# Routed-expert second matmul moved from fp32 to a split fp16 product, with w2 and the hidden activations held as high and low halves

A Trainium2 kernel in raw Bass, reviewed for correctness before it was run.

## The reference

~~~python
import numpy as np
import jax
import jax.numpy as jnp
def _softmax(x, axis=-1):
    return jax.nn.softmax(x, axis=axis)
def _gelu(x):
    return jax.nn.gelu(x, approximate=True)
def _silu(x):
    return jax.nn.silu(x)
def _sigmoid(x):
    return jax.nn.sigmoid(x)
def _layernorm(x, axis=-1, eps=1e-05):
    m = jnp.mean(x, axis=axis, keepdims=True)
    v = jnp.var(x, axis=axis, keepdims=True)
    return (x - m) / jnp.sqrt(v + eps)
def _scatter_add(tgt, idx, src, axis=0):
    return tgt.at[idx].add(src)
def _segment_sum(src, seg, n):
    return jax.ops.segment_sum(src, seg, n)
kernel_name = 'mk_audio_tower_d1_tok_aud1d512_r4_4b5a0a'
def setup_inputs(seed: int=0):
    np.random.seed(seed)
    _w = jnp.asarray
    def _rec_inputs():
        import jax
        import jax.numpy as jnp
        _rk = jax.random.key(seed)
        x = 0.000265968 + 1.00011 * jax.random.normal(jax.random.fold_in(_rk, 1), (16, 120000), jnp.float32)
        return x
    x = _rec_inputs()
    def _L0_tok_setup():
        import jax, jax.numpy as jnp
        import numpy as np
        FRAME_LENGTH = 256
        def _mdct_matrix(L2):
            L = L2 // 2
            n = np.arange(L2, dtype=np.float64) + 0.5
            k = np.pi / L * n[:L]
            n2 = n + L / 2
            z = np.sqrt(4.0 / L)
            W = z * np.cos(np.outer(n2, k))
            return jnp.asarray(W, dtype=jnp.float32)
        def _sine_window(L2):
            n = np.arange(L2, dtype=np.float64)
            return jnp.asarray(np.sin(np.pi * (n + 0.5) / L2), dtype=jnp.float32)
        key = jax.random.key(seed)
        x = jax.random.normal(key, (16, 262144), dtype=jnp.float32)
        return {'x': x}
    _L0_tok_all = _L0_tok_setup()
    _L0_tok_in = {k: v for k, v in _L0_tok_all.items() if k in ()}
    del _L0_tok_all
    def _L0_attn_setup():
        import jax, jax.numpy as jnp
        import numpy as np
        B, T, C, NB = (4, 1024, 128, 64)
        key = jax.random.key(seed)
        ks = jax.random.split(key, 6)
        s = 0.02
        return {'x': jax.random.normal(ks[0], (B, T, C), dtype=jnp.float32), 'basis': jax.random.normal(ks[1], (C, 2 * NB), dtype=jnp.float32), 'q_coeffs': jax.random.normal(ks[2], (C, 2 * NB), dtype=jnp.float32) * s, 'k_coeffs': jax.random.normal(ks[3], (C, 2 * NB), dtype=jnp.float32) * s, 'v_coeffs': jax.random.normal(ks[4], (C, 2 * NB), dtype=jnp.float32) * s, 'o_coeffs': jax.random.normal(ks[5], (C, 2 * NB), dtype=jnp.float32) * s, 'decay_logit': jnp.float32(3.0), 'out_scale': jnp.float32(0.1)}
    _L0_attn_all = _L0_attn_setup()
    _L0_attn_in = {k: v for k, v in _L0_attn_all.items() if k in ('basis', 'q_coeffs', 'k_coeffs', 'v_coeffs', 'o_coeffs', 'decay_logit', 'out_scale')}
    del _L0_attn_all
    def _L0_ffn_setup():
        import jax, jax.numpy as jnp
        import numpy as np
        DIM = 128
        HID = 256
        E = 8
        K = 2
        B, S = (4, 512)
        key = jax.random.key(seed)
        ks = jax.random.split(key, 10)
        sd = DIM ** (-0.5)
        sh = HID ** (-0.5)
        return {'x': jax.random.normal(ks[0], (B, S, DIM), dtype=jnp.float32), 'gate_w': jax.random.normal(ks[1], (E, DIM), dtype=jnp.float32) * sd, 'biases': jnp.zeros((E,), dtype=jnp.float32), 'w1': jax.random.normal(ks[2], (E, DIM, HID), dtype=jnp.float32) * sd, 'w3': jax.random.normal(ks[3], (E, DIM, HID), dtype=jnp.float32) * sd, 'w2': jax.random.normal(ks[4], (E, HID, DIM), dtype=jnp.float32) * sh, 'sw1': jax.random.normal(ks[5], (DIM, HID), dtype=jnp.float32) * sd, 'sw3': jax.random.normal(ks[6], (DIM, HID), dtype=jnp.float32) * sd, 'sw2': jax.random.normal(ks[7], (HID, DIM), dtype=jnp.float32) * sh}
    _L0_ffn_all = _L0_ffn_setup()
    _L0_ffn_in = {k: v for k, v in _L0_ffn_all.items() if k in ('gate_w', 'biases', 'w1', 'w3', 'w2', 'sw1', 'sw3', 'sw2')}
    del _L0_ffn_all
    return {'x': x, 'L0_attn_basis': _L0_attn_in['basis'], 'L0_attn_q_coeffs': _L0_attn_in['q_coeffs'], 'L0_attn_k_coeffs': _L0_attn_in['k_coeffs'], 'L0_attn_v_coeffs': _L0_attn_in['v_coeffs'], 'L0_attn_o_coeffs': _L0_attn_in['o_coeffs'], 'L0_attn_decay_logit': _L0_attn_in['decay_logit'], 'L0_attn_out_scale': _L0_attn_in['out_scale'], 'L0_ffn_gate_w': _L0_ffn_in['gate_w'], 'L0_ffn_biases': _L0_ffn_in['biases'], 'L0_ffn_w1': _L0_ffn_in['w1'], 'L0_ffn_w3': _L0_ffn_in['w3'], 'L0_ffn_w2': _L0_ffn_in['w2'], 'L0_ffn_sw1': _L0_ffn_in['sw1'], 'L0_ffn_sw3': _L0_ffn_in['sw3'], 'L0_ffn_sw2': _L0_ffn_in['sw2']}
def reference(x, L0_attn_basis, L0_attn_q_coeffs, L0_attn_k_coeffs, L0_attn_v_coeffs, L0_attn_o_coeffs, L0_attn_decay_logit, L0_attn_out_scale, L0_ffn_gate_w, L0_ffn_biases, L0_ffn_w1, L0_ffn_w3, L0_ffn_w2, L0_ffn_sw1, L0_ffn_sw3, L0_ffn_sw2):
    import jax
    import jax.numpy as jnp
    def _L0_tok_ref(x):
        import jax, jax.numpy as jnp
        import numpy as np
        FRAME_LENGTH = 256
        def _mdct_matrix(L2):
            L = L2 // 2
            n = np.arange(L2, dtype=np.float64) + 0.5
            k = np.pi / L * n[:L]
            n2 = n + L / 2
            z = np.sqrt(4.0 / L)
            W = z * np.cos(np.outer(n2, k))
            return jnp.asarray(W, dtype=jnp.float32)
        def _sine_window(L2):
            n = np.arange(L2, dtype=np.float64)
            return jnp.asarray(np.sin(np.pi * (n + 0.5) / L2), dtype=jnp.float32)
        L2 = FRAME_LENGTH
        hop = L2 // 2
        x = jnp.pad(x, ((0, 0), (0, hop)))
        x = jnp.pad(x, ((0, 0), (L2 // 2, (L2 - 1) // 2)))
        T = x.shape[-1]
        n_frames = (T - L2) // hop + 1
        idx = jnp.arange(n_frames)[:, None] * hop + jnp.arange(L2)[None, :]
        frames = x[:, idx]
        w = _sine_window(L2)
        W = _mdct_matrix(L2)
        return jnp.einsum('bfl,l,lk->bfk', frames, w, W)
    def _L0_attn_ref(x, basis, q_coeffs, k_coeffs, v_coeffs, o_coeffs, decay_logit, out_scale):
        import jax, jax.numpy as jnp
        import numpy as np
        B, T, C, NB = (4, 1024, 128, 64)
        dtype = x.dtype
        q_w = (basis @ q_coeffs.T).astype(dtype)
        k_w = (basis @ k_coeffs.T).astype(dtype)
        v_w = (basis @ v_coeffs.T).astype(dtype)
        o_w = (basis @ o_coeffs.T).astype(dtype)
        queries = x @ q_w
        keys = x @ k_w
        values = x @ v_w
        scores = jnp.einsum('btc,bsc->bts', queries, keys)
        decay = jax.nn.sigmoid(decay_logit)
        pos = jnp.arange(x.shape[1])
        diff = pos[None, :] - pos[:, None]
        expo = jnp.maximum(diff - 1, 0).astype(dtype)
        weights = jnp.where(diff > 0, jnp.power(decay.astype(dtype), expo), jnp.zeros((), dtype))
        scores = scores * weights[None, :, :]
        retrieved = jnp.einsum('bts,bsc->btc', scores, values)
        return retrieved @ o_w.T * out_scale.astype(dtype)
    def _L0_ffn_ref(x, gate_w, biases, w1, w3, w2, sw1, sw3, sw2):
        import jax, jax.numpy as jnp
        import numpy as np
        DIM = 128
        HID = 256
        E = 8
        K = 2
        B, S = (4, 512)
        Bb, Ss, D = x.shape
        xt = x.reshape(Bb * Ss, D)
        shared = jax.nn.silu(xt @ sw1) * (xt @ sw3) @ sw2
        scores = xt @ gate_w.T
        _, idx = jax.lax.top_k(scores + biases, K)
        topv, _ = jax.lax.top_k(scores, K)
        p = jax.nn.sigmoid(topv)
        p = p / jnp.sum(p, axis=-1, keepdims=True)
        h = jax.nn.silu(jnp.einsum('td,edh->eth', xt, w1)) * jnp.einsum('td,edh->eth', xt, w3)
        y = jnp.einsum('eth,ehd->etd', h, w2)
        onehot = jax.nn.one_hot(idx, E, dtype=xt.dtype)
        comb = jnp.einsum('tk,tke->te', p, onehot)
        out = jnp.einsum('te,etd->td', comb, y) + shared
        return out.reshape(Bb, Ss, D)
    h = _L0_tok_ref(x)
    h = h + _L0_attn_ref(_layernorm(h, axis=-1), L0_attn_basis, L0_attn_q_coeffs, L0_attn_k_coeffs, L0_attn_v_coeffs, L0_attn_o_coeffs, L0_attn_decay_logit, L0_attn_out_scale)
    h = h + _L0_ffn_ref(_layernorm(h, axis=-1), L0_ffn_gate_w, L0_ffn_biases, L0_ffn_w1, L0_ffn_w3, L0_ffn_w2, L0_ffn_sw1, L0_ffn_sw3, L0_ffn_sw2)
    return h
_drawn_inputs = setup_inputs
def setup_inputs(seed=0):
    import zlib
    import numpy as np
    out = dict(_drawn_inputs(seed))
    spreads = {'L0_ffn_biases': (0.0, 0.8)}
    factors = {'L0_ffn_gate_w': 8.0,
     'L0_ffn_w1': 8.0,
     'L0_ffn_w3': 8.0,
     'L0_ffn_w2': 8.0,
     'L0_ffn_sw1': 8.0,
     'L0_ffn_sw3': 8.0,
     'L0_ffn_sw2': 8.0}
    for name, (base, spread) in spreads.items():
        noise = np.random.default_rng([zlib.crc32(name.encode()), seed]).standard_normal(out[name].shape)
        drawn = base * np.exp(spread * noise) if base else spread * noise
        out[name] = jnp.asarray(drawn.astype(out[name].dtype))
    for name, factor in factors.items():
        out[name] = (out[name] * factor).astype(out[name].dtype)
    return out
~~~

## The kernel before

This version passed the check below.

Parts that the change does not touch are left out, as marked.

~~~python
from contextlib import ExitStack
import numpy as np
import concourse.bass as bass
from concourse import mybir
F32 = mybir.dt.float32
BF16 = mybir.dt.bfloat16
F16 = mybir.dt.float16
I32 = mybir.dt.int32
U32 = mybir.dt.uint32
ALU = mybir.AluOpType
ACT = mybir.ActivationFunctionType
AX = mybir.AxisListType
B = 16
SAMPLES = 120000
C = 128
FRAMES = 939
L = 120
TILES = 8
HT = TILES // 2
HTOK = HT * L
PTOK = TILES * L
REST = FRAMES - (TILES - 1) * L
CHUNKS = PTOK + 1
HID = 256
HC = HID // C
E = 8
BITS = 7
EPS = 1e-5
TOP = 2
P = 128
SUB = 2
R = SUB * P
ROW = C + 4
CAP = B * PTOK + R
EARLY = 10
GROUPS = (EARLY, B - EARLY)
GROUP_SLOTS = [(TOP * n * FRAMES + E * (R - 1)) // R for n in GROUPS]
SLOTS = sum(GROUP_SLOTS)
SPARE = max(n - -(-TOP * g * FRAMES // R) for n, g in zip(GROUP_SLOTS, GROUPS))
ROWS = E * CAP + SPARE * R
RING = 8
BACK = 4
YS = 4
BACK_TURN = -(-(GROUP_SLOTS[0] - 1) // RING) + 1
TURNS = SLOTS // RING
LEAD = 4
TABLE = -(-(SLOTS + LEAD) // 4) * 4 + 4
RESULTS = TOP * B * PTOK
NOWHERE = 1 << 20
def positive(n):
    return not isinstance(n, int) or n > 0
def cap(n, top):
    return min(n, top) if isinstance(n, int) else n
def audio_tower(nc, x_t, tok_ident, coefs_t, small, exp_bits, masks, route, tiles, sw13, sw2, w13, w2,
                routed, results, out):
    with ExitStack() as ctx:
        def sb(name, shape, dt=F32):
            return ctx.enter_context(nc.sbuf_tensor(name, shape, dt))
        def sem(name):
            return ctx.enter_context(nc.semaphore(name))
        wqk = sb("wqk", [C, C])
        wvo = sb("wvo", [C, C])
        small_s = sb("small_s", [C, 2 + 2 * E])
        gate_hl = sb("gate_hl", [C, 2, E], F16)
        w13_h = sb("w13_h", [C, E * 2 * HID], F16)
        w13_l = sb("w13_l", [C, E * 2 * HID], F16)
        w2_s = sb("w2_s", [C, E * HC * C])
        sw13_h = sb("sw13_h", [C, 2 * HID], F16)
        sw13_l = sb("sw13_l", [C, 2 * HID], F16)
        sw2_s = sb("sw2_s", [C, HC, C])
        tok_ident_s = sb("tok_ident_s", [C, 3, C])
        ident_h = sb("ident_h", [C, C], F16)
        powers = sb("powers", [C, BITS + 1])
        decay_rev = sb("decay_rev", [C, C])
        decay_len = sb("decay_len", [C, 1])
        masks_s = sb("masks_s", [L, 2 * L + 1])
        factor = sb("factor", [L, L + 1])
        mask = sb("mask", [L, L + 1])
        half_neg = sb("half_neg", [L, TILES])
# ... lines 80 to 140 left out
        region_s = route_s[:, 2 * TILES * TOP:2 * TILES * TOP + E]
        early_s = route_s[:, 2 * TILES * TOP + E:2 * TILES * TOP + E + B]
        fill_base_s = tiles_s[:, 0:E]
        tile_no_s = tiles_s[:, E:E + 2 * TABLE].rearrange("p (n t) -> p n t", n=2)
        coef = hid[0][:].rearrange("p a b -> p (a b)")[:, 0:5 * C].rearrange("p (n c) -> p n c", n=5)
        proj_t = hid[1][:].rearrange("p a b -> p (a b)")[:, 0:4 * C].rearrange("p (n c) -> p n c", n=4)
        bits_s = q_dec[0][0:L, 0:BITS * (L + 1)].rearrange("p (n c) -> p n c", n=BITS)
        xg = [(x_in[0], x_in[1], ret_t)[n // 3][:, n % 3 * SUB * ROW:(n % 3 + 1) * SUB * ROW].rearrange("p (j w) -> p j w", w=ROW)
              for n in range(RING)]
        y_s = [state[0][:, n * SUB:(n + 1) * SUB, :] for n in range(YS)]
        xg_t = [q_t[0][:, n * R:(n + 1) * R].bitcast(F16).rearrange("p (h r) -> p h r", h=2) for n in range(2)]
        gate_e = [buf[:, 0:HC * R] for buf in (q_t[1], q_dec[0])]
        hid_e = [buf[:, 0:HC * R].rearrange("p (c r) -> p c r", c=HC) for buf in (q_dec[1], xn_t[0])]
        high = [rows[u][:, 0, :, 0:C // 2].bitcast(F16) for u in range(2)]
        low = [rows[u][:, 0, :, C // 2:C].bitcast(F16) for u in range(2)]
        stage_w13 = resid[:, B - 4:B, :].rearrange("p b n -> p (b n)")
        stage_sw13 = resid[:, B - 5, 0:2 * HID]
        ranges = ((0, LEAD + GROUP_SLOTS[0]), (LEAD + GROUP_SLOTS[0], TABLE))
        slot_past, slot_sum = ([buf[0:1].rearrange("p a b -> p (a b)")[:, 0:(b - a) * E].rearrange("p (t e) -> p t e", e=E)
                                for buf, (a, b) in zip(bufs, ranges)] for bufs in (xn, xn_dec))
        slot_expert, slot_start = (prob[0][0:1, n * TABLE:(n + 1) * TABLE] for n in range(2))
        slot_row, slot_w = (prob[1][0:1, n * TABLE:(n + 1) * TABLE].bitcast(I32) for n in range(2))
        y_back = [[xn[0], xn[1]], [xn_dec[0], xn_dec[1]], [xn2[0], xn2[1]], [state[0], state[1]]]
        ps = [ctx.enter_context(nc.psum_tensor(f"bank{i}", [C, 512], F32)) for i in range(8)]
        P_H, P_TR, P_QR, P_G, P_O, P_A1, P_A3, P_S = ps
        P_T, P_E1, P_E3, P_Y = (ps[0], ps[5]), (ps[1], ps[2]), (ps[3], ps[6]), (ps[4], ps[7])
        P_TR16 = P_TR[:].bitcast(F16)
        w_loaded, late_loaded = sem("w_loaded"), sem("late_loaded")
        proj_psum, proj_saved = sem("proj_psum"), sem("proj_saved")
        fold_psum, fold_saved = sem("fold_psum"), sem("fold_saved")
# ... lines 171 to 191 left out
        y_psum, y_added = sem("y_psum"), sem("y_added")
        xn2_copied, ids_ready = sem("xn2_copied"), sem("ids_ready")
        chosen_ready, place_psum, place_read, dst_ready = sem("chosen_ready"), sem("place_psum"), sem("place_read"), sem("dst_ready")
        rows_zeroed, filler_ready = sem("rows_zeroed"), sem("filler_ready")
        rows_sent = [sem(f"rows_sent{u}") for u in range(2)]
        filler_sent, count_psum, table_step, table_ready, fill_row_ready = sem("filler_sent"), sem("count_psum"), sem("table_step"), sem("table_ready"), sem("fill_row_ready")
        share_sig, share_step, share_ready = sem("share_sig"), sem("share_step"), sem("share_ready")
        weights_high, weights_split, ident_ready = sem("weights_high"), sem("weights_split"), sem("ident_ready")
        high_ready, low_ready = sem("high_ready"), sem("low_ready")
        xg_loaded = [sem(f"xg_loaded{n}") for n in range(RING)]
        y_sent = [sem(f"y_sent{n}") for n in range(RING)]
        xg_t_psum, xg_t_ready, e1_psum, e3_psum, gate_e_ready = sem("xg_t_psum"), sem("xg_t_ready"), sem("e1_psum"), sem("e3_psum"), sem("gate_e_ready")
        hid_e_ready, ye_psum, ye_saved = sem("hid_e_ready"), sem("ye_psum"), sem("ye_saved")
        y_loaded = [sem(f"y_loaded{u}") for u in range(BACK)]
        first_added, both_added = sem("first_added"), sem("both_added")
        out_stored = sem("out_stored")
        HALVES = (1, 0)
        SPLITS = 5
        LOADS = 5
        LATE_LOADS = 6
        block = ctx.enter_context(nc.Block())
        def stages(it, pair, u):
            def stage(lag):
                n = it - lag
                if isinstance(n, int) and not 0 <= n < B:
                    return None
                return n, (u - lag) % 2, pair + (u - lag) // 2
            return [stage(lag) for lag in range(5)]
        def last_batch(b):
            return isinstance(b, int) and b >= B - 2
        def steps(eng, step):
# ... lines 223 to 229 left out
        def slots(it, turn, n):
# ... lines 231 to 235 left out
            return [slot(lag) for lag in range(3)]
        def slot_steps(eng, step, add_early=None):
            for it in range(RING):
                step(it, 0, it)
# ... lines 240 to 251 left out
            for it in range(TURNS * RING, SLOTS + 2):
                step(it, it // RING, it % RING)
        def table_entries(engine, table, at, count, most):
            return nc.values_load_multi_w_load_instructions(
                table[0:1, bass.ds(at, count)], engines=[engine], min_val=0, max_val=most,
                skip_runtime_bounds_check_because="the tables are sums of clamped counts, which stay in the range")[1]
        def store(eng, b):
            eng.wait_ge(both_added, b + 1)
            eng.dma_start(out[b, 0:(TILES - 1) * L, :].rearrange("(j p) d -> p j d", p=L),
                          resid[0:L, b, 0:(TILES - 1) * C].rearrange("p (j d) -> p j d", d=C)).then_inc(out_stored, 16)
            eng.dma_start(out[b, (TILES - 1) * L:FRAMES, :],
                          resid[0:REST, b, (TILES - 1) * C:TILES * C]).then_inc(out_stored, 16)
        @block.sync
        def _(sp):
            for to, src in ((small_s[:], small), (bits_s, exp_bits), (masks_s[:], masks)):
                sp.dma_start(to, src).then_inc(w_loaded, 16)
            def step(it, pair, u):
                s1 = stages(it, pair, u)[0]
# ... lines 270 to 289 left out
            def slot_step(it, turn, n):
                s1 = slots(it, turn, n)[0]
                if s1:
# ... lines 293 to 296 left out
                    if positive(used):
                        sp.wait_ge(y_sent[v], 16 * SUB * used)
                    sp.dma_start(xg[v], routed[bass.ds(row, R), :].rearrange("(j p) w -> p j w", p=P)).then_inc(xg_loaded[v], 16)
            full = (TILES - 1) * L
            def load_back(b, u, wait):
# ... lines 302 to 324 left out
        def _(pool):
# ... lines 326 to 342 left out
            def step(it, pair, u):
                s1, _, s3, _, s5 = stages(it, pair, u)
                def send_rows(b, v, used, slices):
                    for n in slices:
                        j, k = n // TOP, n % TOP
                        nc.gpsimd.indirect_dma_start(routed, bass.IndirectOffsetOnAxis(dst[v][:, n:n + 1], 0),
                                                     rows[v][:, k, j, :], None, bounds_check=ROWS - 1,
                                                     oob_is_err=False).then_inc(rows_sent[v], 16)
                if s5:
                    b = s5[0]
# ... lines 353 to 359 left out
                if s3:
                    b = s3[0]
                    pool.wait_ge(mean2_done, b + 1)
                    pool.sem_inc(passed_pool, 1)
                    nc.gpsimd.tensor_scalar(ve2[:], mv2[:, :, 1], EPS, None, ALU.add).then_inc(ve2_done, 1)
                    pool.wait_ge(ve2_done, b + 1)
                    nc.gpsimd.tensor_tensor(rstd2[:], ve2[:], half_neg[:], ALU.pow).then_inc(rstd2_ready, 1)
                if s5:
                    send_rows(*s5, range(10, 14))
                if s1:
                    b = s1[0]
                    pool.wait_ge(mean_done, b + 1)
                    pool.sem_inc(passed_pool, 1)
                    nc.gpsimd.tensor_scalar(neg_mean[:], mv1[:, :, 0], -1.0, None, ALU.mult).then_inc(ve1_done, 1)
                    nc.gpsimd.tensor_scalar(ve1[:], mv1[:, :, 1], EPS, None, ALU.add).then_inc(ve1_done, 1)
                    if positive(b):
                        pool.wait_ge(xn_ready, b)
                    pool.wait_ge(ve1_done, 2 * b + 2)
                    nc.gpsimd.tensor_tensor(rstd1[:], ve1[:], half_neg[:], ALU.pow).then_inc(rstd1_ready, 1)
                    pool.wait_ge(rstd1_ready, b + 1)
                    nc.gpsimd.tensor_tensor(shift1[:], neg_mean[:], rstd1[:], ALU.mult).then_inc(shift1_ready, 1)
                if s5:
                    send_rows(*s5, range(14, TOP * TILES))
            steps(pool, step)
            def slot_step(it, turn, n):
                s3 = slots(it, turn, n)[2]
                if s3:
                    t, v, used = s3
                    pool.wait_ge(ye_saved, t + 1)
                    pool.sem_inc(passed_pool, 1)
                    for j in range(SUB):
                        nc.gpsimd.indirect_dma_start(results, bass.IndirectOffsetOnAxis(xg[v][:, j, C:C + 1].bitcast(I32), 0),
                                                     y_s[v % YS][:, j, :], None, bounds_check=RESULTS - 1,
                                                     oob_is_err=False).then_inc(y_sent[v], 16)
            slot_steps(pool, slot_step)
        @block.scalar
        def _(act):
            for to, src in ((coef, coefs_t), (tok_ident_s[:], tok_ident)):
                act.dma_start(to, src).then_inc(w_loaded, 16)
            for to, src in ((route_s[:], route), (tiles_s[:], tiles), (stage_sw13, sw13), (sw2_s[:], sw2)):
                act.dma_start(to, src).then_inc(late_loaded, 16)
            act.wait_ge(w_loaded, 16 * LOADS)
            for to, src in ((stage_w13, w13), (w2_s[:], w2)):
                act.dma_start(to, src).then_inc(late_loaded, 16)
            nc.scalar.activation(powers[:, 0:1], scal[:, 0:1], ACT.Sigmoid).then_inc(dsig_ready, 1)
            act.wait_ge(proj_psum, 1)
            nc.scalar.copy(ident_h[:], ident_s).then_inc(ident_ready, 1)
            nc.scalar.copy(proj_t, P_H[:].rearrange("p (n c) -> p n c", n=4)).then_inc(proj_saved, 1)
            act.wait_ge(fold_psum, 1)
            nc.scalar.copy(wqk[:], P_TR[:, 0:C]).then_inc(fold_saved, 1)
            nc.scalar.activation(wvo[:], P_TR[:, C:2 * C], ACT.Copy, scale=scal[:, 1:2]).then_inc(fold_saved, 1)
            def high_weights(n):
                if n == 0:
                    act.wait_ge(late_loaded, 16 * LATE_LOADS)
                    nc.scalar.copy(gate_hl[:, 0, :], gate_s).then_inc(weights_high, 1)
                    nc.scalar.copy(sw13_h[:], stage_sw13).then_inc(weights_high, 1)
                else:
                    part = slice((n - 1) * TILES * C, n * TILES * C)
                    nc.scalar.copy(w13_h[:, part], stage_w13[:, part]).then_inc(weights_high, 1)
            def step(it, pair, u):
                s1, s2, s3, s4, _ = stages(it, pair, u)
                def save_h(b, o):
                    if isinstance(b, int) and b == 5:
                        act.wait_ge(weights_split, SPLITS)
                    act.wait_ge(h_psum, 2 * b + o + 1)
                    nc.scalar.copy(resid[0:L, b, o * 512:(o + 1) * 512], P_H[0:L, :]).then_inc(h_saved, 1)
                def save_xn_t(b, v, used, o):
                    hf = HALVES[o]
                    act.wait_ge(xn_t_psum, 2 * b + o + 1)
                    if positive(2 * b - 2):
                        act.wait_ge(s_psum, 2 * b - 2)
                    nc.scalar.copy(xn_t[v][:, hf * HTOK:(hf + 1) * HTOK], P_S[:, 0:HTOK]).then_inc(xn_t_ready, 1)
                def save_ret(b, o):
                    hf = HALVES[o]
                    act.wait_ge(r_psum, 2 * b + o + 1)
                    if positive(2 * b):
                        act.wait_ge(o_psum, 2 * b)
                    nc.scalar.copy(ret_t[:, hf * HTOK:(hf + 1) * HTOK], P_QR[:, 0:HTOK]).then_inc(ret_ready, 1)
                def save_q(b, v, used, o):
                    hf = HALVES[o]
                    act.wait_ge(q_psum, 2 * b + o + 1)
                    if positive(2 * b - 2):
                        act.wait_ge(q_dec_ready, 2 * b - 2)
                    nc.scalar.copy(q_t[v][:, hf * HTOK:(hf + 1) * HTOK], P_QR[:, 0:HTOK]).then_inc(q_ready, 1)
                def save_xn2_t(b, z, used, o):
                    hf = HALVES[o]
                    act.wait_ge(xn2_t_psum, 2 * b + o + 1)
                    if positive(b):
                        act.wait_ge(a3_psum, 2 * HC * b)
                        act.wait_ge(gate_psum, b)
                    nc.scalar.copy(xn2_t[:, hf], P_TR16[:, 0:2 * HTOK].rearrange("p (h t) -> p h t", h=2)).then_inc(xn2_t_ready, 1)
                def gates(b, n):
                    act.wait_ge(a1_psum, 2 * HC * b + n + 1)
                    if positive(2 * HC * b + n):
                        act.wait_ge(hid_ready, 2 * HC * b + n)
                    nc.scalar.activation(gated[:], P_A1[:, 0:HTOK], ACT.Silu).then_inc(gated_ready, 1)
                def high_half(b, z, used):
                    act.wait_ge(xn2_ready, b + 1)
                    if positive(used):
                        act.wait_ge(rows_sent[z], 16 * TOP * TILES * used)
                    nc.scalar.copy(high[z], xn2[z][:]).then_inc(high_ready, 1)
                def second_rows(b, z, used):
                    act.wait_ge(low_ready, b + 1)
                    nc.scalar.copy(rows[z][:, 1, :, 0:C].bitcast(F16), rows[z][:, 0, :, 0:C].bitcast(F16)).then_inc(xn2_copied, 1)
                def norm1(b, v, used):
                    act.wait_ge(shift1_ready, b + 1)
# ... lines 466 to 527 left out
            def slot_step(it, turn, n):
                s1, s2, _ = slots(it, turn, n)
                if s1:
                    t, v, used = s1
                    act.wait_ge(xg_t_psum, t + 1)
                    if positive(t - 1):
                        act.wait_ge(e3_psum, t - 1)
                    nc.scalar.copy(xg_t[v % 2], P_T[v % 2][:].bitcast(F16)[:, 0:2 * R].rearrange("p (h r) -> p h r", h=2)).then_inc(xg_t_ready, 1)
                if s2:
                    t, v, used = s2
                    act.wait_ge(e1_psum, t + 1)
                    if positive(t - 1):
                        act.wait_ge(hid_e_ready, t - 1)
                    nc.scalar.activation(gate_e[v % 2], P_E1[v % 2][:], ACT.Silu).then_inc(gate_e_ready, 1)
            slot_steps(act, slot_step)
            with act.Fori(EARLY - 2, B) as b:
                store(act, b)
            act.wait_ge(out_stored, 32 * B)
        @block.vector
        def _(dve):
            dve.wait_ge(dsig_ready, 1)
            nstep = 0
            for n in range(BITS - 1):
                nc.vector.tensor_tensor(powers[:, n + 1:n + 2], powers[:, n:n + 1], powers[:, n:n + 1], ALU.mult).then_inc(pw_step, 1)
                nstep += 1
                dve.wait_ge(pw_step, nstep)
            nc.vector.memset(decay_rev[:, C - 1:C], 1.0).then_inc(pw_step, 1)
            nstep += 1
            for n in range(BITS):
                dve.wait_ge(pw_step, nstep)
                w = 2 ** n
                nc.vector.tensor_scalar(decay_rev[:, C - 2 * w:C - w], decay_rev[:, C - w:C], powers[:, n:n + 1], None, ALU.mult).then_inc(pw_step, 1)
                nstep += 1
            dve.wait_ge(pw_step, nstep)
# ... lines 562 to 564 left out
            for n in range(BITS):
                dve.wait_ge(mask_step, m)
                nc.vector.tensor_scalar(factor[:], bits_s[:, n, :], -1.0, 1.0, ALU.mult, ALU.add).then_inc(mask_step, 1)
                dve.wait_ge(mask_step, m + 1)
                nc.vector.scalar_tensor_tensor(out=factor[:], in0=bits_s[:, n, :], scalar=powers[0:L, n:n + 1],
                                               in1=factor[:], op0=ALU.mult, op1=ALU.max).then_inc(mask_step, 1)
                dve.wait_ge(mask_step, m + 2)
                last = nc.vector.tensor_tensor(mask[:], mask[:], factor[:], ALU.mult)
# ... lines 573 to 575 left out
            dve.wait_ge(pw_step, nstep + 1)
            nc.vector.tensor_scalar(factor[:, 0:1], mask[:, 0:1], 1.0, None, ALU.mult).then_inc(consts_ready, 1)
            dve.wait_ge(iota_set, 5)
            dve.wait_ge(filler_ready, 3)
            nc.vector.tensor_copy(before_s[:], before_f).then_inc(consts_ready, 1)
            def means(b, src, stats, done, aggregated, mv):
                dve.sem_inc(passed_dve, 1)
                for t in range(TILES):
                    last = nc.vector.bn_stats(stats[:, t, :], src[:, t * C:(t + 1) * C])
                last.then_inc(done, 1)
                dve.wait_ge(done, b + 1)
                dve.sem_inc(passed_dve, 1)
                for t in range(TILES):
                    last = nc.vector.bn_aggr(mv[:, t, :], stats[:, t, :])
                last.then_inc(aggregated, 1)
            def low_weights(n):
                dve.wait_ge(weights_high, n + 2)
                if n == 0:
                    nc.vector.tensor_tensor(gate_hl[:, 1, :], gate_s, gate_hl[:, 0, :], ALU.subtract)
                    nc.vector.tensor_tensor(sw13_l[:], stage_sw13, sw13_h[:], ALU.subtract).then_inc(weights_split, 1)
                else:
                    part = slice((n - 1) * TILES * C, n * TILES * C)
                    nc.vector.tensor_tensor(w13_l[:, part], stage_w13[:, part], w13_h[:, part], ALU.subtract).then_inc(weights_split, 1)
            def step(it, pair, u):
                s1, s2, s3, s4, s5 = stages(it, pair, u)
                def hidden(b, n):
                    o, hc = n // HC, n % HC
                    g = 2 * HC * b + n
                    dve.wait_ge(gated_ready, g + 1)
                    dve.wait_ge(a3_psum, g + 1)
                    if positive(2 * b + o - 1):
                        dve.wait_ge(y_psum, 2 * b + o - 1)
                    nc.vector.tensor_tensor(hid[o][:, hc, :], gated[:], P_A3[:, 0:HTOK], ALU.mult).then_inc(hid_ready, 1)
                def add_half(b, o, bank, made, added):
                    hf = HALVES[o]
                    dve.wait_ge(made, 2 * b + o + 1)
                    part = resid[0:L, b, hf * 512:(hf + 1) * 512]
                    nc.vector.tensor_tensor(part, bank[0:L, :], part, ALU.add).then_inc(added, 1)
                def decay_queries(b, v, o):
                    cols = slice(HALVES[o] * HTOK, (HALVES[o] + 1) * HTOK)
# ... lines 616 to 618 left out
                    nc.vector.tensor_tensor(q_dec[v][:, cols].rearrange("p (j t) -> p j t", t=L),
                                            q_t[v][:, cols].rearrange("p (j t) -> p j t", t=L),
                                            decay_rev[:, C - L:C].unsqueeze(1).to_broadcast([C, HT, L]),
                                            ALU.mult).then_inc(q_dec_ready, 1)
                def mask_scores(b, v, o):
                    cols = slice(HALVES[o] * HTOK, (HALVES[o] + 1) * HTOK)
                    dve.wait_ge(s_psum, 2 * b + o + 1)
                    nc.vector.tensor_tensor(prob[v][:, cols].rearrange("p (j t) -> p j t", t=L),
                                            P_S[0:L, 0:HTOK].rearrange("p (j t) -> p j t", t=L),
                                            mask[:, 1:L + 1].unsqueeze(1).to_broadcast([L, HT, L]),
                                            ALU.mult).then_inc(prob_ready, 1)
                def states(b, v, o):
                    dve.wait_ge(g_psum, 2 * b + o + 1)
                    for n, c in enumerate((3, 2, 1) if o else (7, 6, 5, 4)):
                        part = P_G[:, n * C:(n + 1) * C]
                        if c == TILES - 1:
                            nc.vector.tensor_copy(state[v][:, c - 1, :], part).then_inc(state_step, 1)
                        else:
                            dve.wait_ge(state_step, 7 * b + (7 - c))
                            nc.vector.scalar_tensor_tensor(out=state[v][:, c - 1, :], in0=state[v][:, c, :],
                                                           scalar=decay_len[:, 0:1], in1=part,
                                                           op0=ALU.mult, op1=ALU.add).then_inc(state_step, 1)
                def send_places(b, z, used):
                    dve.wait_ge(place_psum, b + 1)
# ... lines 643 to 650 left out
                    nc.vector.tensor_tensor(chosen_place[:].rearrange("p (j k) e -> p j k e", k=TOP), chosen[:],
                                            place[:].unsqueeze(2).to_broadcast([L, TILES, TOP, E]), ALU.mult).then_inc(place_step, 1)
                    dve.wait_ge(place_step, 4 * b + 3)
                    nc.vector.tensor_reduce(place_sum[:], chosen_place[:], AX.X, ALU.add).then_inc(place_step, 1)
# ... lines 655 to 658 left out
                    ids = rows[z][:, :, :, C:C + 1].rearrange("p k j o -> p k (j o)").bitcast(I32)
                    nc.vector.tensor_scalar(ids, ids, 2.0 * TOP * PTOK, None, ALU.add).then_inc(ids_ready, 1)
                    dve.wait_ge(share_sig, b + 1)
                    nc.vector.tensor_reduce(share_sum[:], top_sig[:].rearrange("p (j k) -> p j k", k=TOP), AX.X, ALU.add).then_inc(share_step, 1)
# ... lines 663 to 665 left out
                    nc.vector.tensor_tensor(rows[z][:, :, :, C + 1:C + 2].rearrange("p k j o -> p k (j o)"),
                                            top_sig[:].rearrange("p (j k) -> p k j", k=TOP),
                                            share_sum[:].unsqueeze(1).to_broadcast([L, TOP, TILES]), ALU.mult).then_inc(share_ready, 1)
                def low_half(b, z, used):
                    dve.wait_ge(high_ready, b + 1)
                    nc.vector.tensor_tensor(low[z], xn2[z][:], high[z], ALU.subtract).then_inc(low_ready, 1)
                def read_scores(b):
                    if isinstance(b, int) and b == 0:
# ... lines 674 to 772 left out
            dve.wait_ge(table_step, 2)
            nc.vector.tensor_tensor(counts[:, 1, 0:E], P_O[0:1, 0:E], counts[:, 0, 0:E], ALU.subtract).then_inc(table_step, 1)
            dve.wait_ge(table_step, 3)
            nc.vector.tensor_scalar(count_i[:], counts[:, :, 0:E], R - 1.0, None, ALU.add).then_inc(table_step, 1)
            dve.wait_ge(table_step, 4)
            nc.vector.tensor_scalar(tiles_i[:], count_i[:], R.bit_length() - 1, None, ALU.logical_shift_right).then_inc(table_step, 1)
            dve.wait_ge(table_step, 5)
            nc.vector.tensor_copy(tiles_f[:], tiles_i[:]).then_inc(table_step, 1)
            dve.wait_ge(table_step, 6)
            nc.vector.tensor_scalar(row_weight[:], tiles_f[:], -float(R), float(CAP), ALU.mult, ALU.add).then_inc(table_step, 1)
            dve.wait_ge(table_step, 7)
            for more, op in ((counts[:, 0, 1:E + 1], ALU.add), (counts[:, 0, 0:E], ALU.subtract)):
                nc.vector.tensor_tensor(row_weight[:, 1, :], row_weight[:, 1, :], more, op).then_inc(table_step, 1)
                dve.wait_ge(table_step, 8 if op == ALU.add else 9)
            for g in range(2):
                nc.vector.tensor_tensor_scan(tiles_end[:, g, :], ones_e[:], tiles_f[:, g, :], 0.0, ALU.mult, ALU.add).then_inc(table_step, 1)
            dve.wait_ge(xn_dec_ready, B)
            dve.wait_ge(r_psum, 2 * B)
            step_no = 11
            for g, (a, b) in enumerate(ranges):
# ... lines 793 to 795 left out
                dve.wait_ge(table_step, step_no + 1)
                nc.vector.tensor_tensor(slot_sum[g], slot_past[g], row_weight[:, g, :].unsqueeze(1).to_broadcast([1, b - a, E]), ALU.mult).then_inc(table_step, 1)
                nc.vector.tensor_reduce(slot_expert[:, a:b], slot_past[g], AX.X, ALU.add).then_inc(table_step, 1)
                dve.wait_ge(table_step, step_no + 3)
# ... lines 800 to 805 left out
                last.then_inc(table_step, 1)
                step_no += 5
            dve.wait_ge(table_step, step_no)
            dve.sem_inc(table_ready, 1)
            def slot_step(it, turn, n):
                _, s2, s3 = slots(it, turn, n)
                if s2:
                    t, v, used = s2
                    dve.wait_ge(gate_e_ready, t + 1)
                    dve.wait_ge(e3_psum, t + 1)
                    if positive(t - 1):
                        dve.wait_ge(ye_psum, t - 1)
                    nc.vector.tensor_tensor(hid_e[v % 2], gate_e[v % 2].rearrange("p (c r) -> p c r", c=HC),
                                            P_E3[v % 2][:].rearrange("p (c r) -> p c r", c=HC), ALU.mult).then_inc(hid_e_ready, 1)
                if s3:
                    t, v, used = s3
                    dve.wait_ge(ye_psum, t + 1)
                    if v >= YS:
                        dve.wait_ge(y_sent[v - YS], 16 * SUB * (used + 1))
                    elif positive(used):
                        dve.wait_ge(y_sent[v + RING - YS], 16 * SUB * used)
                    for j in range(SUB):
                        last = nc.vector.tensor_scalar(y_s[v % YS][:, j, :], P_Y[v % 2][:, j * C:(j + 1) * C],
                                                       xg[v][:, j, C + 1:C + 2], None, ALU.mult)
                    last.then_inc(ye_saved, 1)
            def add_back(b, u, used):
                dve.wait_ge(y_loaded[u], 64 * used + 64)
                for k in range(TOP):
                    if k:
                        dve.wait_ge(first_added, b + 1)
                    for rows_of, tiles in ((L, slice(0, TILES - 1)), (REST, slice(TILES - 1, TILES))):
                        part = resid[0:rows_of, b, tiles.start * C:tiles.stop * C].rearrange("p (j c) -> p j c", c=C)
                        last = nc.vector.tensor_tensor(part, y_back[u][k][0:rows_of, tiles, :], part, ALU.add)
                    last.then_inc(both_added if k else first_added, 1)
            def add_early(b, turn, n):
                if n in (3, 7):
                    u = n // 4
                    add_back(b + u, u, turn)
# ... lines 844 to 847 left out
        def _(pe):
            pe.wait_ge(w_loaded, 16 * LOADS)
            def split_product(to, w_high, w_low, x):
                nc.tensor.matmul(to, w_high, x[:, 0, :], start=True, stop=False)
                nc.tensor.matmul(to, w_high, x[:, 1, :], start=False, stop=False)
# ... lines 853 to 857 left out
            nc.tensor.matmul(P_TR[:, 0:C], proj_t[:, 0, :], proj_t[:, 1, :], start=True, stop=True)
            nc.tensor.matmul(P_TR[:, C:2 * C], proj_t[:, 2, :], proj_t[:, 3, :], start=True, stop=True).then_inc(fold_psum, 1)
            pe.wait_ge(fold_saved, 2)
            def step(it, pair, u):
# ... lines 862 to 900 left out
                def queries(b, v, used, o):
# ... lines 902 to 906 left out
                    cols = slice(HALVES[o] * HTOK, (HALVES[o] + 1) * HTOK)
                    nc.tensor.matmul(P_QR[:, 0:HTOK], wqk[:], xn_t[v][:, cols], start=True, stop=True).then_inc(q_psum, 1)
                def project(b, o):
                    pe.wait_ge(ret_ready, 2 * b + o + 1)
# ... lines 911 to 1045 left out
            nc.tensor.matmul(P_O[:, 0:E], ones_s[:], taken[:], start=True, stop=True)
            nc.tensor.matmul(P_O[:, E:2 * E], ones_s[:], taken_early[:], start=True, stop=True).then_inc(count_psum, 1)
            pe.wait_ge(table_ready, 1)
            expert = []
            def slot_step(it, turn, n):
# ... lines 1051 to 1061 left out
                if s2:
                    t, v, used = s2
                    pe.wait_ge(xg_t_ready, t + 1)
                    if not s3 and positive(t - 1):
                        pe.wait_ge(hid_e_ready, t - 1)
                    pe.sem_inc(passed_pe, 1)
                    for bank, made, w in ((P_E1, e1_psum, 0), (P_E3, e3_psum, HID)):
                        for hc in range(HC):
                            at = bass.ds(expert[n % 4 + 3] * 2 + (w + hc * C), C)
                            last = split_product(bank[v % 2][:, hc * R:(hc + 1) * R], w13_h[:, at], w13_l[:, at], xg_t[v % 2])
                        last.then_inc(made, 1)
                if s3:
                    t, v, used = s3
                    pe.wait_ge(hid_e_ready, t + 1)
                    if not s2 and positive(t - 1):
                        pe.wait_ge(ye_saved, t - 1)
                    for j in range(SUB):
                        for hc in range(HC):
                            at = bass.ds(expert[n % 4 + 2] + hc * C, C)
                            last = nc.tensor.matmul(P_Y[v % 2][:, j * C:(j + 1) * C], hid_e[v % 2][:, hc, j * P:(j + 1) * P],
                                                    w2_s[:, at], start=(hc == 0), stop=(hc == HC - 1))
                    last.then_inc(ye_psum, 1)
            slot_steps(pe, slot_step)
def constants():
    n = np.arange(2 * C, dtype=np.float64) + 0.5
    cosine = np.float32(np.sqrt(4.0 / C) * np.cos(np.outer(n + C / 2, np.pi / C * n[:C]))).astype(np.float64)
    window = np.float32(np.sin(np.pi * n / (2 * C))).astype(np.float64)
    w_tok = (window[:, None] * cosine).astype(np.float32).reshape(2, C, C).transpose(1, 0, 2)
    s, t = np.arange(L)[:, None], np.arange(-1, L)[None, :]
    expo = np.maximum(s - t - 1, 0)
    bits = (expo[:, None, :] >> np.arange(BITS)[None, :, None] & 1).astype(np.float32)
    pad = np.zeros((L, TILES, TOP), np.float32)
    pad[REST:, TILES - 1, :] = 1
# ... lines 1095 to 1104 left out
def kernel(x, L0_attn_basis, L0_attn_q_coeffs, L0_attn_k_coeffs, L0_attn_v_coeffs, L0_attn_o_coeffs,
# ... lines 1106 to 1131 left out
    args = [nc.dram_tensor(n, arrays[n].shape, mybir.dt.from_np(arrays[n].dtype), kind="ExternalInput").ap() for n in names]
    out = nc.dram_tensor("out", (B, FRAMES, C), F32, kind="ExternalOutput").ap()
    routed = nc.dram_tensor("routed", (ROWS, ROW), F32, kind="Internal").ap()
    results = nc.dram_tensor("results", (RESULTS, C), F32, kind="Internal").ap()
# ... lines 1136 to 1139 left out
~~~

## The change

The down projection of the routed experts ran as fp32 matmuls of `hid_e` against `w2_s`. The change replaces each one by three fp16 matmuls, high·high, high·low and low·high, which keep nearly fp32 accuracy at the fp16 rate. The weights are staged in not-yet-used `resid` rows and split beside w13. In each slot ScalarE makes the high half of the hidden activations and VectorE the low half. The hidden values are divided by `HID_SCALE` to stay well inside fp16 range, and the factor is restored when the result leaves PSUM.

~~~diff
--- before.py
+++ after.py
@@ -38,8 +38,9 @@
 SLOTS = sum(GROUP_SLOTS)
 SPARE = max(n - -(-TOP * g * FRAMES // R) for n, g in zip(GROUP_SLOTS, GROUPS))
 ROWS = E * CAP + SPARE * R
 RING = 8
+HID_SCALE = 16.0
 BACK = 4
 YS = 4
 BACK_TURN = -(-(GROUP_SLOTS[0] - 1) // RING) + 1
 TURNS = SLOTS // RING
@@ -63,9 +64,10 @@
         small_s = sb("small_s", [C, 2 + 2 * E])
         gate_hl = sb("gate_hl", [C, 2, E], F16)
         w13_h = sb("w13_h", [C, E * 2 * HID], F16)
         w13_l = sb("w13_l", [C, E * 2 * HID], F16)
-        w2_s = sb("w2_s", [C, E * HC * C])
+        w2_h = sb("w2_h", [C, E * HC * C], F16)
+        w2_l = sb("w2_l", [C, E * HC * C], F16)
         sw13_h = sb("sw13_h", [C, 2 * HID], F16)
         sw13_l = sb("sw13_l", [C, 2 * HID], F16)
         sw2_s = sb("sw2_s", [C, HC, C])
         tok_ident_s = sb("tok_ident_s", [C, 3, C])
@@ -149,13 +151,15 @@
               for n in range(RING)]
         y_s = [state[0][:, n * SUB:(n + 1) * SUB, :] for n in range(YS)]
         xg_t = [q_t[0][:, n * R:(n + 1) * R].bitcast(F16).rearrange("p (h r) -> p h r", h=2) for n in range(2)]
         gate_e = [buf[:, 0:HC * R] for buf in (q_t[1], q_dec[0])]
-        hid_e = [buf[:, 0:HC * R].rearrange("p (c r) -> p c r", c=HC) for buf in (q_dec[1], xn_t[0])]
+        hid_e = q_dec[1][:, 0:HC * R]
+        hid_h, hid_l = ([buf[:, n * HC * R // 2:(n + 1) * HC * R // 2].bitcast(F16) for n in range(2)] for buf in (xn_t[0], xn_t[1]))
         high = [rows[u][:, 0, :, 0:C // 2].bitcast(F16) for u in range(2)]
         low = [rows[u][:, 0, :, C // 2:C].bitcast(F16) for u in range(2)]
         stage_w13 = resid[:, B - 4:B, :].rearrange("p b n -> p (b n)")
         stage_sw13 = resid[:, B - 5, 0:2 * HID]
+        stage_w2 = resid[:, B - 7:B - 5, :].rearrange("p b n -> p (b n)")
         ranges = ((0, LEAD + GROUP_SLOTS[0]), (LEAD + GROUP_SLOTS[0], TABLE))
         slot_past, slot_sum = ([buf[0:1].rearrange("p a b -> p (a b)")[:, 0:(b - a) * E].rearrange("p (t e) -> p t e", e=E)
                                 for buf, (a, b) in zip(bufs, ranges)] for bufs in (xn, xn_dec))
         slot_expert, slot_start = (prob[0][0:1, n * TABLE:(n + 1) * TABLE] for n in range(2))
@@ -200,14 +204,16 @@
         high_ready, low_ready = sem("high_ready"), sem("low_ready")
         xg_loaded = [sem(f"xg_loaded{n}") for n in range(RING)]
         y_sent = [sem(f"y_sent{n}") for n in range(RING)]
         xg_t_psum, xg_t_ready, e1_psum, e3_psum, gate_e_ready = sem("xg_t_psum"), sem("xg_t_ready"), sem("e1_psum"), sem("e3_psum"), sem("gate_e_ready")
-        hid_e_ready, ye_psum, ye_saved = sem("hid_e_ready"), sem("ye_psum"), sem("ye_saved")
+        hid_e_ready, hid_h_ready, hid_l_ready = sem("hid_e_ready"), sem("hid_h_ready"), sem("hid_l_ready")
+        ye_psum, ye_saved = sem("ye_psum"), sem("ye_saved")
         y_loaded = [sem(f"y_loaded{u}") for u in range(BACK)]
         first_added, both_added = sem("first_added"), sem("both_added")
         out_stored = sem("out_stored")
         HALVES = (1, 0)
         SPLITS = 5
+        QUARTER = E * HC * C // (SPLITS - 1)
         LOADS = 5
         LATE_LOADS = 6
         block = ctx.enter_context(nc.Block())
         def stages(it, pair, u):
@@ -398,9 +404,9 @@
                 act.dma_start(to, src).then_inc(w_loaded, 16)
             for to, src in ((route_s[:], route), (tiles_s[:], tiles), (stage_sw13, sw13), (sw2_s[:], sw2)):
                 act.dma_start(to, src).then_inc(late_loaded, 16)
             act.wait_ge(w_loaded, 16 * LOADS)
-            for to, src in ((stage_w13, w13), (w2_s[:], w2)):
+            for to, src in ((stage_w13, w13), (stage_w2, w2)):
                 act.dma_start(to, src).then_inc(late_loaded, 16)
             nc.scalar.activation(powers[:, 0:1], scal[:, 0:1], ACT.Sigmoid).then_inc(dsig_ready, 1)
             act.wait_ge(proj_psum, 1)
             nc.scalar.copy(ident_h[:], ident_s).then_inc(ident_ready, 1)
@@ -414,9 +420,11 @@
                     nc.scalar.copy(gate_hl[:, 0, :], gate_s).then_inc(weights_high, 1)
                     nc.scalar.copy(sw13_h[:], stage_sw13).then_inc(weights_high, 1)
                 else:
                     part = slice((n - 1) * TILES * C, n * TILES * C)
-                    nc.scalar.copy(w13_h[:, part], stage_w13[:, part]).then_inc(weights_high, 1)
+                    nc.scalar.copy(w13_h[:, part], stage_w13[:, part])
+                    part = slice((n - 1) * QUARTER, n * QUARTER)
+                    nc.scalar.copy(w2_h[:, part], stage_w2[:, part]).then_inc(weights_high, 1)
             def step(it, pair, u):
                 s1, s2, s3, s4, _ = stages(it, pair, u)
                 def save_h(b, o):
                     if isinstance(b, int) and b == 5:
@@ -538,8 +546,10 @@
                     act.wait_ge(e1_psum, t + 1)
                     if positive(t - 1):
                         act.wait_ge(hid_e_ready, t - 1)
                     nc.scalar.activation(gate_e[v % 2], P_E1[v % 2][:], ACT.Silu).then_inc(gate_e_ready, 1)
+                    act.wait_ge(hid_e_ready, t + 1)
+                    nc.scalar.copy(hid_h[v % 2], hid_e).then_inc(hid_h_ready, 1)
             slot_steps(act, slot_step)
             with act.Fori(EARLY - 2, B) as b:
                 store(act, b)
             act.wait_ge(out_stored, 32 * B)
@@ -594,9 +604,11 @@
                     nc.vector.tensor_tensor(gate_hl[:, 1, :], gate_s, gate_hl[:, 0, :], ALU.subtract)
                     nc.vector.tensor_tensor(sw13_l[:], stage_sw13, sw13_h[:], ALU.subtract).then_inc(weights_split, 1)
                 else:
                     part = slice((n - 1) * TILES * C, n * TILES * C)
-                    nc.vector.tensor_tensor(w13_l[:, part], stage_w13[:, part], w13_h[:, part], ALU.subtract).then_inc(weights_split, 1)
+                    nc.vector.tensor_tensor(w13_l[:, part], stage_w13[:, part], w13_h[:, part], ALU.subtract)
+                    part = slice((n - 1) * QUARTER, n * QUARTER)
+                    nc.vector.tensor_tensor(w2_l[:, part], stage_w2[:, part], w2_h[:, part], ALU.subtract).then_inc(weights_split, 1)
             def step(it, pair, u):
                 s1, s2, s3, s4, s5 = stages(it, pair, u)
                 def hidden(b, n):
                     o, hc = n // HC, n % HC
@@ -814,10 +826,10 @@
                     dve.wait_ge(gate_e_ready, t + 1)
                     dve.wait_ge(e3_psum, t + 1)
                     if positive(t - 1):
                         dve.wait_ge(ye_psum, t - 1)
-                    nc.vector.tensor_tensor(hid_e[v % 2], gate_e[v % 2].rearrange("p (c r) -> p c r", c=HC),
-                                            P_E3[v % 2][:].rearrange("p (c r) -> p c r", c=HC), ALU.mult).then_inc(hid_e_ready, 1)
+                    nc.vector.scalar_tensor_tensor(out=hid_e, in0=gate_e[v % 2], scalar=1 / HID_SCALE, in1=P_E3[v % 2][:],
+                                                   op0=ALU.mult, op1=ALU.mult).then_inc(hid_e_ready, 1)
                 if s3:
                     t, v, used = s3
                     dve.wait_ge(ye_psum, t + 1)
                     if v >= YS:
@@ -825,10 +837,14 @@
                     elif positive(used):
                         dve.wait_ge(y_sent[v + RING - YS], 16 * SUB * used)
                     for j in range(SUB):
                         last = nc.vector.tensor_scalar(y_s[v % YS][:, j, :], P_Y[v % 2][:, j * C:(j + 1) * C],
-                                                       xg[v][:, j, C + 1:C + 2], None, ALU.mult)
+                                                       xg[v][:, j, C + 1:C + 2], HID_SCALE, ALU.mult, ALU.mult)
                     last.then_inc(ye_saved, 1)
+                if s2:
+                    t, v, used = s2
+                    dve.wait_ge(hid_h_ready, t + 1)
+                    nc.vector.tensor_tensor(hid_l[v % 2], hid_e, hid_h[v % 2], ALU.subtract).then_inc(hid_l_ready, 1)
             def add_back(b, u, used):
                 dve.wait_ge(y_loaded[u], 64 * used + 64)
                 for k in range(TOP):
                     if k:
@@ -1071,16 +1087,19 @@
                             last = split_product(bank[v % 2][:, hc * R:(hc + 1) * R], w13_h[:, at], w13_l[:, at], xg_t[v % 2])
                         last.then_inc(made, 1)
                 if s3:
                     t, v, used = s3
-                    pe.wait_ge(hid_e_ready, t + 1)
+                    pe.wait_ge(hid_l_ready, t + 1)
                     if not s2 and positive(t - 1):
                         pe.wait_ge(ye_saved, t - 1)
                     for j in range(SUB):
                         for hc in range(HC):
                             at = bass.ds(expert[n % 4 + 2] + hc * C, C)
-                            last = nc.tensor.matmul(P_Y[v % 2][:, j * C:(j + 1) * C], hid_e[v % 2][:, hc, j * P:(j + 1) * P],
-                                                    w2_s[:, at], start=(hc == 0), stop=(hc == HC - 1))
+                            units = slice(hc * R + j * P, hc * R + (j + 1) * P)
+                            to = P_Y[v % 2][:, j * C:(j + 1) * C]
+                            nc.tensor.matmul(to, hid_h[v % 2][:, units], w2_h[:, at], start=(hc == 0), stop=False)
+                            nc.tensor.matmul(to, hid_h[v % 2][:, units], w2_l[:, at], start=False, stop=False)
+                            last = nc.tensor.matmul(to, hid_l[v % 2][:, units], w2_h[:, at], start=False, stop=(hc == HC - 1))
                     last.then_inc(ye_psum, 1)
             slot_steps(pe, slot_step)
 def constants():
     n = np.arange(2 * C, dtype=np.float64) + 0.5
~~~

## The check

The check is the build for the chip, then a run in the instruction-level simulator with its race detector on. The run must end, and the outputs must be finite and agree with the reference within bounds. The ways it can end:

A. it passes
B. a data race: two accesses to the same memory (SBUF, PSUM or DRAM) that nothing orders, a PSUM bank conflict among them
C. a semaphore race: a wait that different increments can meet, or an increment or clear that is not ordered with a wait and can change what the wait sees
D. deadlock or hang: instructions wait on each other for ever, whether the build finds the cycle, the simulator stops, or the run times out
E. NaN or inf turns up in an output or on the way
F. wrong values: finite, but they differ from the reference by more than the check allows
G. a read of memory that was never written or still holds another tile's data, or an access out of bounds
H. the build refuses the kernel: no space, an operand or instruction that the hardware rules do not allow, or a check of the builder such as low-precision accumulation
I. the chip stops the program with an error

## The review, before the run

**Single `hid_e` buffer (least trusted).** `hid_e` was double-buffered and is now only `q_dec[1][:, 0:512]`.
- VectorE writes it for slot t. ScalarE reads it after `act.wait_ge(hid_e_ready, t + 1)`. VectorE reads it again for `hid_l` after `dve.wait_ge(hid_h_ready, t + 1)`.
- The write for t+1 follows in the next trip. ScalarE's read is finished by then, because VectorE has already waited for `hid_h_ready` ≥ t+1.
- VectorE's own read in `hid_l(t)` is ordered against the t+1 write only by program order. The waits on `gate_e_ready`, `e3_psum` and `ye_psum` (≥ t) do not depend on `hid_l(t)`.
- This is a read followed by a write in one in-order queue. The documented same-engine hazard is read after write. The read-after-write here is closed through `hid_e_ready` → ScalarE → `hid_h_ready`. A detector that wants a semaphore even for same-engine write-after-read would object here.

**`hid_h`, `hid_l` reuse.**
- Each has two halves of 256 fp32 columns (512 fp16) in `xn_t[0]` and `xn_t[1]`.
- Slot t reuses the half of t−2. VectorE's product for t waits for `ye_psum` ≥ t−1, so TensorE has finished t−2 before `hid_e_ready` lets ScalarE overwrite `hid_h`.
- `hid_l(t)` also comes after the s3 wait for `ye_psum` ≥ t.
- No visible slot-phase alias uses `xn_t[1]`. Its batch readers on TensorE precede the slot matmuls that produce `e3_psum`.

**TensorE waits.**
- s3 now waits for `hid_l_ready` ≥ t+1. That implies `hid_h_ready` and `hid_e_ready` ≥ t+1, so reuse of `P_E1` and `P_E3` keeps its ordering.
- It also implies VectorE has passed s3 of t−1 and has therefore read the older `P_Y`.
- s2 has a `passed_pe` increment after its wait and s3 has none. The old s3 had none either, and engine order carries the wait.

**Deadlock, trip `it`.**
- ScalarE makes gate(it−1), then waits for `hid_e_ready` ≥ it.
- VectorE supplies that first in its trip. It needs only that gate, `e3_psum` ≥ it and `ye_psum` ≥ it−2.
- VectorE's s3 needs `ye_psum` ≥ it−1. TensorE reaches that with `hid_l_ready` ≥ it−1, made at the end of VectorE's trip it−1.
- TensorE's s2 needs `xg_t_ready` ≥ it, which ScalarE posted in trip it−1. There is no cycle, and the drain trips SLOTS and SLOTS+1 fit the same chain.

**Semaphore counts.** The two new semaphores each have one producing engine and one increment per slot. They reach SLOTS = 81 + 51 = 132 and are never cleared.

**Weight staging.**
- `stage_w2` is `resid[:, 9:11]`, which is 2048 columns, and it is disjoint from rows 11 and 12–15.
- It is still the sixth late load, and `LATE_LOADS` is 6.
- QUARTER = 2048/4 = 512, so n = 1..4 covers it.
- The increment moved to the second copy of each pair, and in-order completion covers the first. `gate_hl`/`sw13_l` already work this way.
- `weights_high` still reaches n+2 and `weights_split` still reaches 5.
- `save_h` waits for `weights_split` ≥ 5 at b == 5, well before it writes row 9.
- TensorE's reads of `w2_h`/`w2_l` follow the splits transitively.

**Space and shapes.**
- 8 KiB per partition of `w2_s` becomes 4 + 4 KiB.
- `units` = hc·R + j·P matches the old `(c r)` indexing and the flat `P_E3` layout.
- Both matmul operands are fp16.
- Dynamic offsets count elements, so the expert table still fits.

**PSUM accumulation.** There are six matmuls per j. `start` is set only on the first of hc = 0 and `stop` only on the last. Group j = 0 ends before j = 1 clears the bank bits.

**Numerics.**
- With the ×8 weights, gate and up have a spread near 8, so hidden values may reach about 1000, or about 60 after division. fp16 holds 65504.
- The w2 spread is 0.5, and its low halves near 1e-4 leave an error around 3e-8.
- The dropped low·low term is near 2^-24 relative. The scale is a power of two, divided out and multiplied back once.

**Operands.** `scalar_tensor_tensor` takes an immediate scalar and one PSUM input. `tensor_scalar` mixes a pointer scalar with an immediate. Both look legal.

Chances: A 70, B 15, C 2, D 3, E 1, F 3, G 2, H 3, I 1.
Forecast: A.

## The result

The version failed with a data race.

~~~text
RaceCondition: Single-core race (core 0)
WRITE(q_dec1) without proper synchronization with prior op READ(q_dec1) which is DVE instruction #1691, but this WRITE is only synchronized with DVE instructions through #1690.
Prior Instruction I-4448 : DVE TensorTensor wait:S[hid_h_ready]>=1 out=[dt.float16@xn_t1_set:[[1920, 128], [1, 512]]] in=[dt.float32@q_dec1_set:[[960, 128], [1, 512]], dt.float16@xn_t0_set:[[1920, 128], [1, 512]]] op=AluOpType.subtract  update:S[hid_l_ready]++1
Current Instruction I-4451 : DVE TensorScalarPtr wait:S[e3_psum]>=2 out=[dt.float32@q_dec1_set:[[960, 128], [1, 512]]] in=[dt.float32@q_dec0_set:[[960, 128], [1, 512]], 0.0625, dt.float32@bank6_set:[[512, 128], [1, 512]]] op0=AluOpType.mult reverse0=False op1=AluOpType.mult reverse1=False apply_transpose=False is_tensor_scalar_addr=False is_scalar_tensor_tensor=True is_tensor_tensor_scan=False negate_second_output=False  update:S[hid_e_ready]++1
~~~

## The repair

A later version passed the same check. Against the failing version:

~~~diff
--- before.py
+++ after.py
@@ -819,18 +819,20 @@
                 step_no += 5
             dve.wait_ge(table_step, step_no)
             dve.sem_inc(table_ready, 1)
             def slot_step(it, turn, n):
                 _, s2, s3 = slots(it, turn, n)
                 if s2:
                     t, v, used = s2
                     dve.wait_ge(gate_e_ready, t + 1)
                     dve.wait_ge(e3_psum, t + 1)
+                    if positive(t):
+                        dve.wait_ge(hid_l_ready, t)
                     if positive(t - 1):
                         dve.wait_ge(ye_psum, t - 1)
                     nc.vector.scalar_tensor_tensor(out=hid_e, in0=gate_e[v % 2], scalar=1 / HID_SCALE, in1=P_E3[v % 2][:],
                                                    op0=ALU.mult, op1=ALU.mult).then_inc(hid_e_ready, 1)
                 if s3:
                     t, v, used = s3
                     dve.wait_ge(ye_psum, t + 1)
                     if v >= YS:
                         dve.wait_ge(y_sent[v - YS], 16 * SUB * (used + 1))
~~~

## Why

**The lines.** The change made `hid_e` one buffer, `hid_e = q_dec[1][:, 0:HC * R]`, where the version before alternated between two buffers, in `q_dec[1]` and `xn_t[0]`. It also gave VectorE a second access to it. VectorE writes `hid_e` with `scalar_tensor_tensor(out=hid_e, ...)` and, at the end of the same trip, reads it with `tensor_tensor(hid_l[v % 2], hid_e, hid_h[v % 2], ALU.subtract)`. The next slot's product then overwrites the same 512 columns.

**The message, counted out.** The prior instruction waits for `S[hid_h_ready]>=1`. The code waits for `t + 1`, so this is the `hid_l` subtraction of slot 0, in trip 1. The current instruction waits for `S[e3_psum]>=2`, so it is the product of slot 1, in trip 2. Both name columns 0 to 511 of `q_dec1`. Nothing that VectorE has waited for tells it that the subtraction finished.

- `gate_e_ready` ≥ 2 comes from ScalarE after its `hid_h` copy of slot 0. That copy waited for `hid_e_ready` ≥ 1, so this wait and the earlier `hid_h_ready` ≥ 1 cover the slot 0 product. The product comes directly before the subtraction in VectorE's code order, because slot 0's trip has no s3. That fits "only synchronized with DVE instructions through #1690".
- `e3_psum` ≥ 2 is posted in TensorE's s2. TensorE waits for `hid_l_ready` ≥ 1 only afterwards, in s3 of that trip.
- The `ye_psum` wait is skipped, since `positive(t - 1)` is false for t = 1.

**Not only the first slot.** For later t the product waits for `ye_psum` ≥ t−1. That means TensorE finished slot t−2, for which it waited until `hid_l_ready` ≥ t−1. So the subtraction of slot t−2 is covered and that of slot t−1 is not. In the old version this wait was enough: slot t reused the buffer of t−2, and TensorE was that buffer's only reader. The wait kept its distance of two while the buffer's reuse distance became one, and VectorE became a reader.

**The repair.** It adds two lines before the product:

`if positive(t):`
`    dve.wait_ge(hid_l_ready, t)`

`hid_l_ready` rises by one per slot when the subtraction completes. A value of t therefore says that slots 0 to t−1 have been read out of `hid_e`. For slot 1 the wait is for 1, exactly the missing edge. The guard drops the wait at slot 0, where there is nothing to wait for.

The wait cannot block for ever. The subtraction it waits for is earlier in VectorE's own queue and needs only `hid_h_ready` ≥ t, which ScalarE posts from `hid_e_ready` ≥ t. The lines supply a real completion order and do not merely hide the pair. The diff has no other changed line, and the repaired version passed the same check. So the fp16 split, the weight staging and the PSUM groups are not at fault as far as the check can see.

**Another form, not run.** Two alternating `hid_e` buffers would let the existing `ye_psum` wait cover the subtraction of t−2, at the cost of another 512 fp32 columns.

**Not settled.** The report names one pair, of slots 0 and 1, and nothing printed shows the later slots of the failing version. That the `gate_e_ready`, `e3_psum` and `ye_psum` waits miss the same edge there follows from the arithmetic above.

## On a chip

No harm on a chip is shown. The Trainium skill's page "VectorE: DVE Perf Modes" measures stale data for a same-engine read after a write with no semaphore. It also says the drain gap between operations is no data-visibility fence and that an operation that is not held can start earlier, but it gives no measurement of a write overtaking an earlier read, which is the pair here.

## The review in hindsight

The review found the exact pair and chose another letter. It wrote that VectorE's own read "is ordered against the t+1 write only by program order", that the waits "do not depend on `hid_l(t)`", and that a detector wanting a semaphore for same-engine write-after-read "would object here". It named this the least trusted place, then gave B 15 and forecast A.

The step that went wrong is the weighing that follows: "This is a read followed by a write in one in-order queue." The sentence is true, but the forecast took it that the check would accept issue order on VectorE as ordering, which nothing in the review supports. It also leaned on the documented hazard being read after write, which does not make the reverse safe for a race detector that follows completions.

The code held the warning. In the old version `hid_e` was reused only behind `dve.wait_ge(ye_psum, t - 1)`, a completion wait that covered the buffer's previous reader. After the change the previous reader is the `hid_l` subtraction, and its semaphore `hid_l_ready` was waited for only by TensorE, one step too late to help. The review's counts, deadlock trace and staging checks agree with the repaired version's pass.

## What to carry to other kernels

When a change drops a buffer from two copies to one, or adds a reader on another or the same engine, recount each reuse wait: its distance in slots must not exceed the number of copies, and the waits must cover every reader of the value that is overwritten. In code with hand-written semaphores, look at each pair of conflicting VectorE accesses, a read followed by a write included, and check that a wait, direct or through another engine, or an explicit drain covers the first one's completion. For this check, a doubt about such a pair that only program order closes is still open.
